# A change to a kernel

A Trainium2 kernel in raw Bass for eight cores. Each change is traced through the code before it is run; then its result is given, and at the end why.

## The inputs

From the reference program:

~~~python
kernel_name = 'mk_xattn_seq_d4_seqx_r4_b9c2e9'
~~~

The reference program's inputs, by name, type and shape, before any split over the cores:

~~~text
x: float32 [8, 256, 256]
ctx_768: float32 [8, 77, 192]
mask_BxS2_if1: int32 [8, 77]
L0_xattn_ln1_g: float32 [256]
L0_xattn_ln1_b: float32 [256]
L0_xattn_ln2_g: float32 [256]
L0_xattn_ln2_b: float32 [256]
L0_xattn_ln3_g: float32 [256]
L0_xattn_ln3_b: float32 [256]
L0_xattn_sa_wq: float32 [256, 1024]
L0_xattn_sa_wk: float32 [256, 1024]
L0_xattn_sa_wv: float32 [256, 1024]
L0_xattn_sa_wo: float32 [1024, 256]
L0_xattn_sa_bo: float32 [256]
L0_xattn_ca_wq: float32 [256, 1024]
L0_xattn_ca_wk: float32 [192, 1024]
L0_xattn_ca_wv: float32 [192, 1024]
L0_xattn_ca_wo: float32 [1024, 256]
L0_xattn_ca_bo: float32 [256]
L0_xattn_ff_w1: float32 [256, 2048]
L0_xattn_ff_b1: float32 [2048]
L0_xattn_ff_w2: float32 [1024, 256]
L0_xattn_ff_b2: float32 [256]
L1_xattn_wq1: float32 [1024, 256]
L1_xattn_wk1: float32 [1024, 256]
L1_xattn_wv1: float32 [1024, 256]
L1_xattn_wo1: float32 [256, 1024]
L1_xattn_bo1: float32 [256]
L1_xattn_wq2: float32 [1024, 256]
L1_xattn_wk2: float32 [1024, 192]
L1_xattn_wv2: float32 [1024, 192]
L1_xattn_wo2: float32 [256, 1024]
L1_xattn_bo2: float32 [256]
L1_xattn_w_geglu: float32 [2048, 256]
L1_xattn_b_geglu: float32 [2048]
L1_xattn_w_ffout: float32 [256, 1024]
L1_xattn_b_ffout: float32 [256]
L1_xattn_ln1_g: float32 [256]
L1_xattn_ln1_b: float32 [256]
L1_xattn_ln2_g: float32 [256]
L1_xattn_ln2_b: float32 [256]
L1_xattn_ln3_g: float32 [256]
L1_xattn_ln3_b: float32 [256]
L2_xattn_Wq: float32 [256, 2048]
L2_xattn_Wk: float32 [192, 2048]
L2_xattn_Wv: float32 [192, 2048]
L2_xattn_Wo: float32 [2048, 256]
L2_xattn_gamma: float32 [256]
L2_xattn_beta: float32 [256]
L3_xattn_ln1_g: float32 [256]
L3_xattn_ln1_b: float32 [256]
L3_xattn_ln2_g: float32 [256]
L3_xattn_ln2_b: float32 [256]
L3_xattn_ln3_g: float32 [256]
L3_xattn_ln3_b: float32 [256]
L3_xattn_Wq1: float32 [256, 1024]
L3_xattn_Wk1: float32 [256, 1024]
L3_xattn_Wv1: float32 [256, 1024]
L3_xattn_Wo1: float32 [1024, 256]
L3_xattn_bo1: float32 [256]
L3_xattn_Wq2: float32 [256, 1024]
L3_xattn_Wk2: float32 [192, 1024]
L3_xattn_Wv2: float32 [192, 1024]
L3_xattn_Wo2: float32 [1024, 256]
L3_xattn_bo2: float32 [256]
L3_xattn_Wff1: float32 [256, 2048]
L3_xattn_bff1: float32 [2048]
L3_xattn_Wff2: float32 [1024, 256]
L3_xattn_bff2: float32 [256]
~~~

## The kernel

This version passes the check below. Parts that the changes do not touch are left out, as marked.

~~~python
import numpy as np
import concourse.bass as bass
from concourse import mybir
F32 = mybir.dt.float32
F32R = mybir.dt.float32r
I32 = mybir.dt.int32
ALU = mybir.AluOpType
ACT = mybir.ActivationFunctionType
AX = mybir.AxisListType
P = 128
NCORES = 8
SEQ, DM = 256, 256
NKEY, DCTX = 77, 192
KEYP = NKEY + 1
HEADS, DH = 16, 64
DATT = HEADS * DH
SCALE = DH ** -0.5
PAIRS = HEADS // 2
DFF = 4 * DM
FFT = DFF // P
MHEADS, MDH = 8, 256
MPAIRS = MHEADS // 2
MSCALE = MDH ** -0.5
JT = SEQ // P
KT = DM // P
CROWS, CT = 96, DCTX // 96
CHUNK = 1024
NSLOT = 12
NSTAGE = 5
NWHOLE = 6
EPS = 1e-5
MASKED = 2.0 ** 127
BLOCKS = 3
PHASES = [("self", 0), ("cross", 0), ("ff", 0), ("self", 1), ("cross", 1), ("ff", 1), ("masked", 0),
          ("self", 2), ("cross", 2), ("ff", 2)]
MASKED_PHASE = 6
EARLY_CONTEXT = MASKED_PHASE + 2
FOLD_AFTER = {1: 0, 2: 1, 4: 2, 5: 3}
FOLD_NAMES = ("MK", "MQ", "MV", "MO")
CHUNKS_OF = {
# ... lines 41 to 45 left out
CONTEXT = ["K0", "V0", "K1", "V1"]
SPLIT_NAMES = [(_g, _n) for _g, (_kind, _) in enumerate(PHASES) for _n in CHUNKS_OF[_kind]]
WHOLE_NAMES = []
# ... lines 49 to 53 left out
WHOLE_AFTER = {7: 6, 20: 1, 22: 2, 23: 1, 25: 1, 26: 3, 31: 4, 39: 3, 40: 1, 44: 3, 48: 3}
STREAM = []
# ... lines 56 to 59 left out
INDEX = {key: i for i, key in enumerate(STREAM)}
NCHUNKS = len(STREAM)
WHOLE = [INDEX[key] for key in WHOLE_NAMES]
SPLIT = [INDEX[key] for key in SPLIT_NAMES]
NTH = {i: n for part in (WHOLE, SPLIT) for n, i in enumerate(part)}
BY_VECTOR = SPLIT[0:3]
BY_POOL = SPLIT[3:]
SPLIT_BY = [18, 22, 27, 36, 40, 45, 48, 54, 54, 54]
def rows_of(i):
    g, name = STREAM[i]
    return CROWS if name[:2] in ("MK", "MV") or (PHASES[g][0] == "cross" and name[0] in "KV") else P
def build(nc, x_in, w_in, ctx_in, mask_in, ln_in, ffb_in, bias_in, mln_in, out):
    def sem(name):
        return nc.alloc_semaphore(name)
    def sb(name, shape, dtype=F32):
        return nc.alloc_sbuf_tensor(name, shape, dtype)
    def ps(name):
        return nc.alloc_psum_tensor(name, [P, 512], F32)
    X = sb("X", [P, JT, DM])
    W = sb("W", [P, NSLOT, 2, CHUNK], F32R)
# ... lines 80 to 98 left out
    V = sb("V", [P, JT, HEADS, DH])
    mv_ = V[0:KEYP, :, :, :].rearrange("p j i d -> p (j i d)")
    Vc = sb("Vc", [NKEY, HEADS, DH])
# ... lines 102 to 105 left out
    oTh, oTl = sb("oTh", [P, 2, SEQ], F32R), sb("oTl", [P, 2, SEQ], F32R)
# ... lines 107 to 114 left out
    bankQ, bankO, bankM, bankA = ps("Q"), ps("O_ps"), ps("M"), ps("A")
# ... lines 116 to 140 left out
    xhat_ready, xT_ready, hT32_ready, hTh_ready, hT_ready = (
        sem("xhat_ready"), sem("xT_ready"), sem("hT32_ready"), sem("hTh_ready"), sem("hT_ready"))
    fold_ready, fold_done = sem("fold_ready"), sem("fold_done")
    S = {}
# ... lines 145 to 152 left out
        S[kind] = {n: sem(f"{kind}_{n}") for n in names.split()}
    went_on = {nc.gpsimd.engine: sem("pool_went_on"), nc.vector.engine: sem("dve_went_on")}
    def after(eng, semaphore, count):
        if count > 0:
            eng.wait_ge(semaphore, count)
    def hold(eng, semaphore, count):
        eng.wait_ge(semaphore, count)
        eng.sem_inc(went_on[eng.engine], 1)
    def norms(g):
        return sum(PHASES[i][0] != "masked" for i in range(g + 1))
# ... lines 163 to 175 left out
    def split_of(i):
        return (vector_split, 2 * BY_VECTOR.index(i) + 2) if i in BY_VECTOR else (pool_split, BY_POOL.index(i) + 1)
    def high(i):
        return W[0:rows_of(i), NTH[i] % NSLOT, 0, :]
    def low(i):
        return W[0:rows_of(i), NTH[i] % NSLOT, 1, :]
    def staged(i):
        return stage[0:rows_of(i), NTH[i] % NSTAGE, :]
    def stage_arrival(i):
        return stage_loaded[NTH[i] % NSTAGE], 16 * (NTH[i] // NSTAGE + 1)
    def whole(i):
        return W32[0:rows_of(i), NTH[i] % NWHOLE, :]
    def arrive(pe, g, name):
        i = INDEX[g, name]
        if i in WHOLE:
            pe.wait_ge(whole_loaded[NTH[i] % NWHOLE], 16 * (NTH[i] // NWHOLE + 1))
        else:
            pe.wait_ge(*split_of(i))
    def w_tile(g, name, lo, n):
        i = INDEX[g, name]
        return high(i)[:, lo:lo + n], low(i)[:, lo:lo + n]
    def whole_tile(g, name, lo, n):
        return whole(INDEX[g, name])[:, lo:lo + n]
    def product(o, lhs, rhs, start, stop, **kw):
        nc.tensor.matmul(o, lhs[0], rhs[0], start=start, stop=False, **kw)
        nc.tensor.matmul(o, lhs[0], rhs[1], start=False, stop=False, **kw)
        return nc.tensor.matmul(o, lhs[1], rhs[0], start=False, stop=stop, **kw)
    def product_early(pe, terms, late, high_there, low_there, starts=(0,), between=lambda: None):
        low_passes = []
        for n, (o, lhs, rhs, _) in enumerate(terms):
            if n < len(high_there):
                pe.wait_ge(*high_there[n])
            nc.tensor.matmul(o, lhs[0], rhs[0], start=(n in starts), stop=False, skip_group_check=True)
            nc.tensor.matmul(o, *((lhs[1], rhs[0]) if late else (lhs[0], rhs[1])), start=False, stop=False,
                             skip_group_check=True)
        between()
        for n, (o, lhs, rhs, last) in enumerate(terms):
            if n < len(low_there):
                pe.wait_ge(*low_there[n])
            low_passes.append(nc.tensor.matmul(o, *((lhs[0], rhs[1]) if late else (lhs[1], rhs[0])), start=False,
                                               stop=last, skip_group_check=True))
        return low_passes
    hT = [(hTh[:, k, :], hTl[:, k, :]) for k in range(KT)]
    def hT_there(g):
        return [[(semaphore, KT * (norms(g) - 1) + k + 1) for k in range(KT)] for semaphore in (hTh_ready, hT_ready)]
    def hT_tokens(j):
        return [(hTh[:, k, j * P:(j + 1) * P], hTl[:, k, j * P:(j + 1) * P]) for k in range(KT)]
    def turnbank(g):
        return bankM, bankT[1]
    def wholebank(g):
        bank = bankQ if PHASES[g][0] == "ff" else bankT[0]
        return bank[:, :].rearrange("p (k t) -> p k t", k=KT)
    def pe_turn_x(pe, g):
        masked = PHASES[g][0] == "masked"
        source = X if masked else xhat
        for j in range(JT):
            if masked:
                pe.wait_ge(x_done, JT * (g - 1) + j + 1)
            else:
                pe.wait_ge(xhat_ready, JT * (norms(g) - 1) + j + 1)
            for k in range(KT):
                t = nc.tensor.transpose(turnbank(g)[k][:, j * P:(j + 1) * P], source[:, j, k * P:(k + 1) * P],
                                        ident[:, :])
                if j == JT - 1:
                    t.then_inc(xT_ready, 1)
    def weigh_pair(pe, s, p, bank, heads, keys, values, there):
        for k, v in enumerate(values):
            for hh in range(2):
                if k == 0 and hh < len(there):
                    pe.wait_ge(*there[hh])
                m = nc.tensor.matmul(bank[hh * DH:(hh + 1) * DH, 0:SEQ], v[:, 2 * p + hh, :],
                                     probT[0:keys, heads[hh][0], heads[hh][1] + k * SEQ:heads[hh][1] + (k + 1) * SEQ],
                                     start=(k == 0), stop=(k == len(values) - 1), skip_group_check=True)
        m.then_inc(s["o_ready"], 1)
    def o_project(pe, s, g, r, p):
        if p % 4 == 0:
            arrive(pe, g, f"O{p // 4}")
        if p == 0:
            after(pe, x_done, JT * g)
        rhs = w_tile(g, f"O{p // 4}", (p % 4) * DM, DM)
        terms = [(accum[:, j, :], [o[:, p % 2, j * P:(j + 1) * P] for o in (oTh, oTl)], rhs, p == PAIRS - 1)
                 for j in range(JT)]
        product_early(pe, terms, 0, [(s["o_high"], PAIRS * r + p + 1)], [(s["o_split"], PAIRS * r + p + 1)],
                      starts=(0,) if p == 0 else ())[-1].then_inc(s["o_step"], 1)
    def pe_self(pe, g):
        s, r = S["self"], PHASES[g][1]
        def qk(p):
            if p % 2 == 0:
                arrive(pe, g, f"QK{p // 2}")
            if p > 0:
                pe.wait_ge(s["qk_copied"], PAIRS * r + p)
            if p == 0:
                after(pe, fold_done, folded_before(g) - 1)
                if g + 1 == EARLY_CONTEXT:
                    pe.wait_ge(S["cross"]["k_copied"], 2 * r + 1)
            terms = [(bankQ[:, half * SEQ:(half + 1) * SEQ],
                      w_tile(g, f"QK{p // 2}", half * 512 + k * 256 + (p % 2) * P, P), hT[k], k == KT - 1)
                     for k in range(KT) for half in range(2)]
            there = [[signal for signal in part for half in range(2)] for part in hT_there(g)] if p == 0 else ((), ())
            product_early(pe, terms, 1, *there)[-1].then_inc(s["qk_ready"], 1)
        def values(n):
            half, j = n // 2, n % 2
            if j == 0:
                arrive(pe, g, f"V{half}")
            if n == 2 and g + 1 == EARLY_CONTEXT:
                pe.wait_ge(S["cross"]["k_copied"], 2 * r + 2)
            if n == 3:
                after(pe, fold_done, folded_before(g))
            for k in range(KT):
                m = product(valuebank[n][:, :], hT_tokens(j)[k], w_tile(g, f"V{half}", k * 512, 512),
                            start=(k == 0), stop=(k == KT - 1))
            m.then_inc(s["v_ready"], 1)
        def scores(p):
            pe.wait_ge(s["qk_copied"], PAIRS * r + p + 1)
            if p == 0:
                after(pe, fold_done, folded_before(g))
                if g + 1 == EARLY_CONTEXT:
                    pe.wait_ge(S["cross"]["v_copied"], 2 * r + 2)
            else:
                pe.wait_ge(s["p_norm"], HEADS * r + 2 * p - 1)
            u = p % 2
            halves_ = [slice(0, DH), slice(DH, 2 * DH)]
            for j in range(JT):
                for hh, i in enumerate(halves_):
                    m = nc.tensor.matmul(headbank[(2 * p + hh) % 3][:, j * SEQ:(j + 1) * SEQ], qkT[i, u, j * P:(j + 1) * P],
                                         qkT[i, u, SEQ:2 * SEQ], start=True, stop=True)
            m.then_inc(s["s_ready"], 1)
        def turn(h):
            pe.wait_ge(s["p_norm"], HEADS * r + h + 1)
            if h < 2:
                pe.wait_ge(s[("v_by_act", "v_by_dve")[h]], 2 * r + 1)
            else:
                pe.wait_ge(s[("pT_by_act", "pT_by_dve")[h % 2]], PAIRS * r + h // 2)
            for k in range(JT):
                for j in range(JT):
                    t = nc.tensor.transpose(bankT[h % 2][:, k * SEQ + j * P:k * SEQ + (j + 1) * P],
                                            prob[:, h % 2, j * SEQ + k * P:j * SEQ + (k + 1) * P],
                                            ident[:, :])
            t.then_inc(s["pT_ready"], 1)
        def weigh(p):
            after(pe, s["o_split"], PAIRS * r + p)
            if p == 0:
                pe.wait_ge(s["v_by_act"], 2 * r + 2)
                pe.wait_ge(s["v_by_dve"], 2 * r + 2)
            there = [(s[n], PAIRS * r + p + 1) for n in ("pT_by_act", "pT_by_dve")]
            weigh_pair(pe, s, p, bankO, [(0, 0), (1, 0)], P, [V[:, j, :, :] for j in range(JT)], there)
# ... lines 322 to 328 left out
        for p in range(PAIRS):
# ... lines 330 to 335 left out
            if p + 2 < PAIRS:
                qk(p + 2)
            elif p + 2 == PAIRS and g + 1 != EARLY_CONTEXT:
                cross_keys(pe, g + 1, 0)
            if p >= 1 and p != PAIRS - 2:
                o_project(pe, s, g, r, p - 1)
            weigh(p)
        o_project(pe, s, g, r, PAIRS - 1)
        if g + 1 != EARLY_CONTEXT:
            cross_values(pe, g + 1, 0)
            cross_keys(pe, g + 1, 1)
        pe_turn_x(pe, g + 1)
    def cross_keys(pe, g, half):
        s, r = S["cross"], PHASES[g][1]
        arrive(pe, g, f"K{half}")
        if r == 0 and half == 0:
            pe.wait_ge(ctx_loaded, 16)
            pe.wait_ge(ctx_padded, 1)
        for i in range(4):
            for c in range(CT):
                m = nc.tensor.matmul(keybank[half][:, i * KEYP:(i + 1) * KEYP],
                                     whole_tile(g, f"K{half}", c * 512 + i * P, P), ctx[:, c, :],
                                     start=(c == 0), stop=(c == CT - 1))
        m.then_inc(s["k_ready"], 1)
    def cross_valuebank(g, half):
        return bankS[1] if half == 0 else bankS[0] if g == EARLY_CONTEXT else bankA
    def cross_values(pe, g, half):
        s, r = S["cross"], PHASES[g][1]
        arrive(pe, g, f"V{half}")
        for c in range(CT):
            m = nc.tensor.matmul(cross_valuebank(g, half)[0:NKEY, :], ctx[:, c, 0:NKEY],
                                 whole_tile(g, f"V{half}", c * 512, 512), start=(c == 0), stop=(c == CT - 1))
        m.then_inc(s["v_ready"], 1)
    def pe_cross(pe, g):
        s, r = S["cross"], PHASES[g][1]
        def query(p):
            if p % 4 == 0:
                arrive(pe, g, f"Q{p // 4}")
            after(pe, s["q_copied"], PAIRS * r + p - 1)
            terms = [(query_bank(p), w_tile(g, f"Q{p // 4}", k * 512 + (p % 4) * P, P), hT[k], k == KT - 1)
                     for k in range(KT)]
            low = product_early(pe, terms, 1, *(hT_there(g) if p == 0 else ((), ())))
            low[-1].then_inc(s["q_ready"], 1)
        def scores(p):
            if p in (0, PAIRS // 2):
                pe.wait_ge(s["k_copied"], 2 * r + 1 + p // (PAIRS // 2))
            if p >= 2:
                pe.wait_ge(s["p_norm"], PAIRS * r + p - 1)
            if p == 1:
                pe.wait_ge(s["v_copied"], 2 * r + 1)
            u = p % 2
            pe.wait_ge(s["q_copied"], PAIRS * r + p + 1)
            for j in range(JT):
                m = nc.tensor.matmul(bankS[u][:, j * 2 * KEYP:(j + 1) * 2 * KEYP], qkT[:, u, j * P:(j + 1) * P],
                                     kT[:, p, :, :].rearrange("p e c -> p (e c)"), start=True, stop=True)
            m.then_inc(s["s_ready"], 1)
        def turn(p):
            pe.wait_ge(s["p_norm"], PAIRS * r + p + 1)
            if p >= 2:
                pe.wait_ge(s["pT_copied"], PAIRS * r + p - 1)
            turn_quad(p % 2, bankT[p % 2]).then_inc(s["pT_ready"], 1)
        def weigh(p):
            after(pe, s["o_split"], PAIRS * r + p)
            if p == 0:
                pe.wait_ge(s["v_copied"], 2 * r + 2)
                pe.wait_ge(s["k_copied"], 2 * r + 2)
            weigh_pair(pe, s, p, bankO, [(p % 2, 0), (p % 2, SEQ)], NKEY, [Vc[:, :, :]], [(s["pT_copied"], PAIRS * r + p + 1)])
        query(0)
        query(1)
        scores(0)
        query(2)
        scores(1)
        if g != EARLY_CONTEXT:
            pe.wait_ge(x_done, JT * g)
            cross_values(pe, g, 1)
        for p in range(PAIRS):
            turn(p)
            if p + 3 < PAIRS:
                query(p + 3)
            if p == PAIRS - 4:
                scores(PAIRS - 2)
            if 2 <= p != PAIRS - 2:
                o_project(pe, s, g, r, p - 2)
            if p >= 1:
                weigh(p - 1)
            if p == PAIRS - 2:
                o_project(pe, s, g, r, p - 2)
            if p + 2 < PAIRS - 2:
                scores(p + 2)
            elif p == PAIRS - 4:
                scores(PAIRS - 1)
            if p == PAIRS - 3 and g in FOLD_AFTER:
                fold_unit(pe, g, 0)
        weigh(PAIRS - 1)
        o_project(pe, s, g, r, PAIRS - 2)
        o_project(pe, s, g, r, PAIRS - 1)
        pe_fold(pe, g)
    def query_bank(p):
        return qkbank[p % 2][:, 0:SEQ]
    def turn_quad(u, bank):
        for j in range(JT):
            for hh in range(2):
                i, o = 2 * j + hh, quad_of(j, hh)
                t = nc.tensor.transpose(bank[0:NKEY, o * P:(o + 1) * P], prob[:, u, i * NKEY:(i + 1) * NKEY], ident[:, :])
        return t
    def folded_before(g):
        return MPAIRS * sum(i < g for i in FOLD_AFTER)
    def fold_bank(g, u):
        return foldbank["last" if g + 1 == MASKED_PHASE else PHASES[g][0]][u]
    def fold_unit(pe, g, u):
        stage_ = FOLD_AFTER[g]
        name = f"{FOLD_NAMES[stage_]}{u}"
        arrive(pe, g, name)
        bank = fold_bank(g, u)
        if bank is bankA:
            pe.wait_ge(x_done, JT * (g + 1))
        if stage_ > 0 and stage_ != 2:
            pe.wait_ge(fold_done, MPAIRS * (stage_ - 1) + u + 1)
        if stage_ in (0, 2):
            for i in range(4):
                for c in range(CT):
                    m = nc.tensor.matmul(bank[:, i * KEYP:(i + 1) * KEYP], whole_tile(g, name, c * 512 + i * P, P),
                                         ctx[:, c, :], start=(c == 0), stop=(c == CT - 1))
        elif stage_ == 1:
            for k in range(KT):
                for hh in range(2):
                    i = 2 * k + hh
                    for d in range(2):
                        m = nc.tensor.matmul(bank[:, i * KEYP:(i + 1) * KEYP],
                                             whole_tile(g, name, (2 * hh + d) * DM + k * P, P),
                                             foldT[:, 4 * u + 2 * hh + d, :], start=(d == 0), stop=(d == 1))
        else:
            for hh in range(2):
                for d in range(2):
                    m = nc.tensor.matmul(bank[0:KEYP, hh * DM:(hh + 1) * DM], foldT[:, 4 * u + 2 * hh + d, :],
                                         whole_tile(g, name, (2 * hh + d) * DM, DM), start=(d == 0), stop=(d == 1))
        m.then_inc(fold_ready, 1)
    def pe_fold(pe, g):
        if g in FOLD_AFTER:
            for u in range(1, MPAIRS):
                fold_unit(pe, g, u)
        if g + 1 < len(PHASES):
            pe_turn_x(pe, g + 1)
    def pe_ff(pe, g):
        s, r = S["ff"], PHASES[g][1]
        def up(i):
            if i % 2 == 0:
                arrive(pe, g, f"GA{i // 2}")
            after(pe, s["f_split"], FFT * r + i - 2)
            if i < 2:
                after(pe, fold_done, folded_before(g) - 1 + i)
            terms = [(bank[i % 3][:, 0:SEQ], w_tile(g, f"GA{i // 2}", half * 512 + k * 256 + (i % 2) * P, P), hT[k],
                      k == KT - 1) for half, bank in enumerate((gatebank, upbank)) for k in range(KT)]
            if i == 0:
                low = product_early(pe, terms, 1, *hT_there(g), starts=(0, KT))
# ... lines 491 to 494 left out
        def down(i):
            if i % 4 == 0:
                arrive(pe, g, f"D{i // 4}")
            if i == 0:
                after(pe, x_done, JT * g)
            rhs = w_tile(g, f"D{i // 4}", (i % 4) * DM, DM)
            terms = [(accum[:, j, :], [f[:, i % 2, j * P:(j + 1) * P] for f in (qkh, qkl)], rhs, i == FFT - 1)
                     for j in range(JT)]
            product_early(pe, terms, 0, [(s["f_high"], FFT * r + i + 1)], [(s["f_split"], FFT * r + i + 1)],
                          starts=(0,) if i == 0 else ())[-1].then_inc(s["f_step"], 1)
        up(0)
        up(1)
# ... lines 507 to 514 left out
    def pe_masked(pe, g):
        s = S["masked"]
        def scores(u):
            if u == 0:
                pe.wait_ge(fold_done, MPAIRS * 2)
                pe.wait_ge(mask_ready, 3)
            if u >= 2:
                pe.wait_ge(fold_done, MPAIRS * 3 + 2)
            for j in range(JT):
                o = scorebank[u][:, j * 2 * KEYP:(j + 1) * 2 * KEYP]
                for k in range(KT):
                    if u == 0 and j == 0:
                        pe.wait_ge((xT_by_act, xT_by_dve)[k], 1)
                    nc.tensor.matmul(o, xT[:, k, j * P:(j + 1) * P],
                                     mkT[:, 4 * u + 2 * k:4 * u + 2 * k + 2, :].rearrange("p i c -> p (i c)"),
                                     start=(j == 0 and k == 0), stop=False, skip_group_check=True)
                m = nc.tensor.matmul(o, ones[:, :], maskrow[:, :, :].rearrange("p e c -> p (e c)"), start=False, stop=True,
                                     skip_group_check=True)
            m.then_inc(s["s_ready"], 1)
        def turn(u):
            pe.wait_ge(s["p_norm"], u + 1)
            if u == 1:
                pe.wait_ge(xT_by_dve, 1)
            after(pe, s["pT_copied"], u - 1)
            turn_quad(u % 2, maskedbank[u % 2]).then_inc(s["pT_ready"], 1)
        def weigh(u):
            if u == 0:
                pe.wait_ge(fold_done, MPAIRS * 4)
            pe.wait_ge(s["pT_copied"], u + 1)
            for j in range(JT):
                for hh in range(2):
                    i = quad_of(j, hh)
                    m = nc.tensor.matmul(accum[:, j, :], probT[0:NKEY, u % 2, i * P:(i + 1) * P],
                                         mv_[0:NKEY, (2 * u + hh) * MDH:(2 * u + hh + 1) * MDH],
                                         start=(u == 0 and j == 0 and hh == 0), stop=(u == MPAIRS - 1 and hh == 1),
                                         skip_group_check=True)
            m.then_inc(s["o_step"], 1)
        scores(0)
        scores(1)
# ... lines 554 to 565 left out
        pe_turn_x(pe, g + 1)
    def copy(o, i):
        return nc.scalar.activation(o, i, ACT.Copy)
    def act_split(act, i, halves_=range(2)):
        for half in halves_:
            if half == 0:
                act.wait_ge(*stage_arrival(i))
            part = slice(half * CHUNK // 2, (half + 1) * CHUNK // 2)
            copy(high(i)[:, part], staged(i)[:, part]).then_inc(vector_high, 1)
    def act_hT_high(act, g):
        for k in range(KT):
            act.wait_ge(xT_ready, KT * g + k + 1)
            source = turnbank(g)[k][:, 0:SEQ]
            if k > 0:
                act.wait_ge(hT32_ready, KT * (norms(g) - 1) + 1)
            gain, offset = gain_of(g, k)
            i = nc.scalar.activation(hTh[:, k, :], source, ACT.Identity, scale=gain, bias=offset)
            i.then_inc(hTh_ready, 1)
    def act_x_copy(act, g):
        act.wait_ge(xT_ready, KT * g + 1)
        copy(xT[:, 0, :], turnbank(g)[0][:, 0:SEQ]).then_inc(xT_by_act, 1)
    def act_o_high(act, s, r, p, bank=bankO):
        act.wait_ge(s["o_ready"], PAIRS * r + p + 1)
        after(act, s["o_step"], PAIRS * r + p - 1)
        copy(oTh[:, p % 2, :], bank[:, 0:SEQ]).then_inc(s["o_high"], 1)
    def act_bias(act, g):
        n = norms(g) + 1
        if PHASES[g][0] != "masked" and n < norms(len(PHASES) - 1):
            after(act, xb_done, n - 1)
            act.dma_start(bias[:, n % 2, :], bias_in[n:n + 1, :].partition_broadcast(P)).then_inc(bias_loaded[n % 2], 16)
    def act_k_copy(act, r, half):
        s = S["cross"]
        if half == 0:
            act.wait_ge(keys_zeroed, 1)
        act.wait_ge(s["k_ready"], 2 * r + half + 1)
        for e in range(2):
            i = copy(*key_columns(half, e))
        i.then_inc(s["k_copied"], 1)
    def act_cross_v(act, g, half):
        s, r = S["cross"], PHASES[g][1]
        act.wait_ge(s["v_ready"], 2 * r + half + 1)
        copy(Vc[:, 8 * half:8 * half + 8, :], bank_pairs(cross_valuebank(g, half), NKEY)).then_inc(s["v_copied"], 1)
    def act_self(act, g):
        s, r = S["self"], PHASES[g][1]
        c = S["cross"]
        def qk_copy(p):
            act.wait_ge(s["qk_ready"], PAIRS * r + p + 1)
            after(act, s["s_ready"], PAIRS * r + p - 1)
            nc.scalar.activation(qkT[:, p % 2, 0:SEQ], bankQ[:, 0:SEQ], ACT.Copy, scale=SCALE)
            copy(qkT[:, p % 2, SEQ:512], bankQ[:, SEQ:512]).then_inc(s["qk_copied"], 1)
        def v_copy(n):
            half, j = n // 2, n % 2
            act.wait_ge(s["v_ready"], 4 * r + n + 1)
            copy(value_columns(P, j, half), bank_pairs(valuebank[n], P)).then_inc(s["v_by_act"], 1)
        def exps(h):
            act.wait_ge(s["max_ready"], HEADS * r + h + 1)
            u, hh = h // 2 % 2, h % 2
            bank = headbank[h % 3]
            for j in range(JT):
                e = nc.scalar.activation(bank[:, j * SEQ:(j + 1) * SEQ],
                                         bank[:, j * SEQ:(j + 1) * SEQ], ACT.Exp,
                                         bias=negmax[:, hh, j:j + 1], accum_out=sums[:, u, 2 * hh + j:2 * hh + j + 1])
            e.then_inc(s["exp_done"], 1)
        def pT_copy(h):
            act.wait_ge(s["pT_ready"], HEADS * r + h + 1)
            after(act, s["o_ready"], PAIRS * r + h // 2)
            copy(probT[:, h % 2, :], bankT[h % 2][:, :]).then_inc(s["pT_by_act"], 1)
        qk_copy(0)
        if g == 0:
            act_split(act, BY_VECTOR[2])
        v_copy(0)
        exps(0)
        qk_copy(1)
        exps(1)
        v_copy(2)
        for p in range(PAIRS):
            pT_copy(2 * p)
            if p + 1 < PAIRS:
                exps(2 * p + 2)
            if p + 2 < PAIRS:
                qk_copy(p + 2)
            if p + 1 < PAIRS:
                exps(2 * p + 3)
            if p + 2 == PAIRS and g + 1 != EARLY_CONTEXT:
                act_k_copy(act, r, 0)
            act_o_high(act, s, r, p)
        if g + 1 != EARLY_CONTEXT:
            act_cross_v(act, g + 1, 0)
        act_hT_high(act, g + 1)
        if g + 1 != EARLY_CONTEXT:
            act_k_copy(act, r, 1)
        act_bias(act, g)
    def value_columns(keys, j, half):
        return V[0:keys, j, 8 * half:8 * half + 8, :]
    def bank_pairs(bank, keys):
        return bank[0:keys, :].rearrange("p (i d) -> p i d", i=8)
    def key_columns(half, e):
        rows_ = slice(e * DH, (e + 1) * DH)
        return (kT[rows_, half * 4:(half + 1) * 4, e, :],
                keybank[half][rows_, 0:4 * KEYP].rearrange("p (i c) -> p i c", i=4))
    def act_cross(act, g):
        s, r = S["cross"], PHASES[g][1]
        def q_copy(p):
            act.wait_ge(s["q_ready"], PAIRS * r + p + 1)
            after(act, s["s_ready"], PAIRS * r + p - 1)
            nc.scalar.activation(qkT[:, p % 2, 0:SEQ], query_bank(p), ACT.Copy, scale=SCALE)\
                .then_inc(s["q_copied"], 1)
        def exps(p):
            act.wait_ge(s["max_ready"], PAIRS * r + p + 1)
            for j in range(JT):
                e = exp_tiles(p % 2, bankS[p % 2], j)
            e.then_inc(s["exp_done"], 1)
        q_copy(0)
        q_copy(1)
        exps(0)
        q_copy(2)
        exps(1)
        for p in range(PAIRS):
            if p == PAIRS - 3:
                exps(p + 1)
            if p == 0:
                if g != EARLY_CONTEXT:
                    act_cross_v(act, g, 1)
            elif p < PAIRS - 3:
                exps(p + 1)
            if p + 3 < PAIRS:
                q_copy(p + 3)
            if p >= 1:
                act_o_high(act, s, r, p - 1)
            if p == PAIRS - 3:
                exps(p + 2)
        act_fold(act, g, lambda: act_o_high(act, s, r, PAIRS - 1), ACT.Gelu)
        act_bias(act, g)
    def exp_tiles(u, bank, j):
        for hh in range(2):
            i = 2 * j + hh
            scores = bank[:, i * KEYP:i * KEYP + NKEY]
            e = nc.scalar.activation(scores, scores, ACT.Exp, bias=negmax[:, u, i:i + 1], accum_out=sums[:, u, i:i + 1])
        return e
    def quad_of(j, hh):
        return 2 * hh + j
    def act_fold(act, g, before_last=lambda: None, table=None):
        def load_table():
            if table is not None:
                nc.scalar.activation(warm[:, 1:2], warm[:, 0:1], table)
        def fold_copy(u):
            stage_ = FOLD_AFTER[g]
            act.wait_ge(fold_ready, MPAIRS * stage_ + u + 1)
            source = fold_bank(g, u)
            if stage_ == 3:
                i = copy(mv_[:, 512 * u:512 * (u + 1)], source[0:KEYP, :])
            else:
                i = nc.scalar.activation((mkT if stage_ == 1 else foldT)[:, 4 * u:4 * u + 4, :],
                                         source[:, 0:4 * KEYP].rearrange("p (i c) -> p i c", i=4), ACT.Copy,
                                         scale=MSCALE if stage_ == 1 else 1.0)
            i.then_inc(fold_done, 1)
        folds = g in FOLD_AFTER
        if folds:
            fold_copy(0)
        before_last()
        load_table()
        if folds:
            fold_copy(1)
            fold_copy(2)
        if g + 1 == MASKED_PHASE:
            act_x_copy(act, g + 1)
        elif g + 1 < len(PHASES):
            act_hT_high(act, g + 1)
        if folds:
            fold_copy(3)
    def act_ff(act, g):
        s, r = S["ff"], PHASES[g][1]
        if r == 0:
            act.wait_ge(consts_loaded, 32)
        def gelu(i):
            act.wait_ge(s["g_ready"], FFT * r + i + 1)
            after(act, s["f_ready"], FFT * r + i - 1)
            nc.scalar.activation(prob[:, i % 2, 0:SEQ], gatebank[i % 3][:, 0:SEQ], ACT.Gelu,
                                 bias=ffb[:, r, FFT + i:FFT + i + 1]).then_inc(s["gelu_done"], 1)
        def f_high(i):
            act.wait_ge(s["f_ready"], FFT * r + i + 1)
            after(act, s["f_step"], FFT * r + i - 1)
            copy(qkh[:, i % 2, 0:SEQ], upbank[i % 3][:, 0:SEQ]).then_inc(s["f_high"], 1)
        for i in range(FFT):
            gelu(i)
            f_high(i)
        act_fold(act, g, table=ACT.Exp if g + 1 < len(PHASES) else None)
        act_bias(act, g)
    def act_masked(act, g):
        s = S["masked"]
        def exps(u):
            act.wait_ge(s["max_ready"], u + 1)
            for j in range(JT):
                e = exp_tiles(u % 2, scorebank[u], j)
            e.then_inc(s["exp_done"], 1)
        for u in range(MPAIRS):
            exps(u)
        act_k_copy(act, BLOCKS - 1, 0)
        act_cross_v(act, EARLY_CONTEXT, 0)
        act_cross_v(act, EARLY_CONTEXT, 1)
        act_k_copy(act, BLOCKS - 1, 1)
        act_hT_high(act, g + 1)
    def minus(o, a, high_):
        return nc.vector.tensor_tensor(o, a, high_.bitcast(F32), ALU.subtract)
    def dve_split(dve, i, halves_=range(2)):
        for half in halves_:
            dve.wait_ge(vector_high, 2 * BY_VECTOR.index(i) + half + 1)
            part = slice(half * CHUNK // 2, (half + 1) * CHUNK // 2)
            minus(low(i)[:, part], staged(i)[:, part], high(i)[:, part]).then_inc(vector_split, 1)
    def dve_stats(dve, n, written):
        for j in range(JT):
            hold(dve, *written(j))
            nc.vector.bn_stats(bnst[:, j, :], X[:, j, :]).then_inc(bn_ready, 1)
        for j in range(JT):
            hold(dve, bn_ready, JT * n + j + 1)
            nc.vector.bn_aggr(mv[:, j, :], bnst[:, j, :]).then_inc(ln_stats, 1)
        dve.wait_ge(ln_stats, JT * (n + 1))
        nc.vector.tensor_scalar(veps[:, :], mv[:, :, 1], EPS, None, ALU.add).then_inc(ln_eps, 1)
    def dve_xhat(dve, g):
        dve.wait_ge(rstd_ready, g + 1)
        for j in range(JT):
            nc.vector.tensor_scalar(xhat[:, j, :], X[:, j, :], mv[:, j, 0:1], rstd[:, j:j + 1],
                                    ALU.subtract, ALU.mult).then_inc(xhat_ready, 1)
    def gain_of(g, k):
        kind, blk = PHASES[g]
        row = blk * 3 + ("self", "cross", "ff").index(kind)
        return lnT[:, 0, row, k:k + 1], lnT[:, 1, row, k:k + 1]
    def gain_of(g, k):
        kind, blk = PHASES[g]
        row = blk * 3 + ("self", "cross", "ff").index(kind)
        return lnT[:, 0, row, k:k + 1], lnT[:, 1, row, k:k + 1]
    def dve_hT_low(dve, g):
# ... lines 798 to 806 left out
        for k in range(KT):
            dve.wait_ge(hTh_ready, KT * (norms(g) - 1) + k + 1)
            minus(hTl[:, k, :], hT32[:, k, :], hTh[:, k, :]).then_inc(hT_ready, 1)
    def dve_norm_into(dve, g):
        if PHASES[g][0] == "masked":
            dve.wait_ge(xT_ready, KT * (g + 1))
            nc.vector.tensor_copy(xT[:, 1, :], turnbank(g)[1][:, 0:SEQ]).then_inc(xT_by_dve, 1)
        else:
            dve_stats(dve, g, lambda j: (x_done, JT * (g - 1) + j + 1))
            dve_xhat(dve, g)
            dve_hT_low(dve, g)
    def dve_mask(dve):
        dve.wait_ge(consts_loaded, 32)
        for e in range(2):
            i = nc.vector.tensor_scalar(mask32[:, e, 0:NKEY], maskint[:, :], 0.0, 1.0, ALU.not_equal, ALU.subtract)
        i.then_inc(mask_ready, 1)
        dve.wait_ge(mask_ready, 1)
        nc.vector.tensor_scalar(maskrow[:, :, :], mask32[:, :, :], MASKED, None, ALU.mult).then_inc(mask_ready, 1)
        nc.vector.tensor_copy(ones[:, :], ones32[:, :]).then_inc(mask_ready, 1)
    def dve_o_low(dve, s, r, p, bank=bankO):
        dve.wait_ge(s["o_high"], PAIRS * r + p + 1)
        minus(oTl[:, p % 2, :], bank[:, 0:SEQ], oTh[:, p % 2, :]).then_inc(s["o_split"], 1)
    def dve_residual(dve, g, step, count):
        dve.wait_ge(step, count)
        dve.wait_ge(xb_done, norms(g))
        for j in range(JT):
            nc.vector.tensor_tensor(X[:, j, :], accum[:, j, :], X[:, j, :], ALU.add).then_inc(x_done, 1)
    def dve_self(dve, g):
        s, r = S["self"], PHASES[g][1]
        c = S["cross"]
        def maxima(h):
            dve.wait_ge(s["s_ready"], PAIRS * r + h // 2 + 1)
            nc.vector.tensor_reduce(negmax[:, h % 2, 0:JT], headbank[h % 3][:, :].rearrange("p (j k) -> p j k", j=JT),
                                    AX.X, ALU.max, negate=True).then_inc(s["max_ready"], 1)
        def v_copy(n):
            half, j = n // 2, n % 2
            dve.wait_ge(s["v_ready"], 4 * r + n + 1)
            nc.vector.tensor_copy(value_columns(P, j, half), bank_pairs(valuebank[n], P)).then_inc(s["v_by_dve"], 1)
        def normalise(h):
            u, at = h // 2 % 2, slice(2 * (h % 2), 2 * (h % 2) + 2)
            dve.wait_ge(s["exp_done"], HEADS * r + h + 1)
            nc.vector.reciprocal(rsum[:, u, at], sums[:, u, at]).then_inc(s["sum_inv"], 1)
            dve.wait_ge(s["sum_inv"], HEADS * r + h + 1)
            after(dve, s["pT_ready"], HEADS * r + h - 1)
            nc.vector.tensor_tensor(prob[:, h % 2, :].rearrange("p (j k) -> p j k", j=JT),
                                    headbank[h % 3][:, :].rearrange("p (j k) -> p j k", j=JT),
                                    rsum[:, u, at].unsqueeze(2).broadcast_to([P, JT, SEQ]), ALU.mult)\
                .then_inc(s["p_norm"], 1)
        def pT_copy(h):
            dve.wait_ge(s["pT_ready"], HEADS * r + h + 1)
            after(dve, s["o_ready"], PAIRS * r + h // 2)
            nc.vector.tensor_copy(probT[:, h % 2, :], bankT[h % 2][:, :]).then_inc(s["pT_by_dve"], 1)
        if g == 0:
            dve_split(dve, BY_VECTOR[2])
        v_copy(1)
        maxima(0)
        maxima(1)
        normalise(0)
        v_copy(3)
        for p in range(PAIRS):
            normalise(2 * p + 1)
            if p > 0:
                dve_o_low(dve, s, r, p - 1)
            if p + 1 < PAIRS:
                maxima(2 * p + 2)
                maxima(2 * p + 3)
            pT_copy(2 * p + 1)
            if p + 1 < PAIRS:
                normalise(2 * p + 2)
        dve_o_low(dve, s, r, PAIRS - 1)
        dve_residual(dve, g, s["o_step"], PAIRS * (r + 1))
        dve_stats(dve, g + 1, lambda j: (x_done, JT * g + j + 1))
        dve_xhat(dve, g + 1)
        dve_hT_low(dve, g + 1)
        if g == 0:
            dve_mask(dve)
    def quad(u):
        return prob[:, u, 0:4 * NKEY].rearrange("p (i k) -> p i k", i=4)
    def bank_quad(bank):
        return bank[:, 0:4 * KEYP].rearrange("p (i k) -> p i k", i=4)[:, :, 0:NKEY]
    def dve_cross(dve, g):
        s, r = S["cross"], PHASES[g][1]
        def maxima(p):
            dve.wait_ge(s["s_ready"], PAIRS * r + p + 1)
            nc.vector.tensor_reduce(negmax[:, p % 2, :], bank_quad(bankS[p % 2]), AX.X, ALU.max, negate=True)\
                .then_inc(s["max_ready"], 1)
        def pT_copy(p):
            after(dve, s["o_ready"], PAIRS * r + p - 1)
            pT_copy_quad(dve, s, PAIRS * r, p, bankT[p % 2])
        def normalise(p):
            after(dve, s["pT_ready"], PAIRS * r + p - 1)
            normalise_quad(dve, s, PAIRS * r, p, bankS[p % 2])
        maxima(0)
        maxima(1)
        normalise(0)
        normalise(1)
        for p in range(PAIRS):
            if 1 < p < PAIRS - 3:
                maxima(p + 1)
            if p == PAIRS - 3:
                maxima(p + 2)
                normalise(p + 1)
            pT_copy(p)
            if p == 0:
                maxima(2)
            elif p < PAIRS - 3:
                normalise(p + 1)
            if p == PAIRS - 4:
                maxima(p + 2)
            if p >= 1:
                dve_o_low(dve, s, r, p - 1)
            if p == PAIRS - 3:
                normalise(p + 2)
        dve_o_low(dve, s, r, PAIRS - 1)
        dve_residual(dve, g, s["o_step"], PAIRS * (r + 1))
        dve_norm_into(dve, g + 1)
    def normalise_quad(dve, s, done, p, bank):
        dve.wait_ge(s["exp_done"], done + p + 1)
        nc.vector.reciprocal(rsum[:, p % 2, :], sums[:, p % 2, :]).then_inc(s["sum_inv"], 1)
        dve.wait_ge(s["sum_inv"], done + p + 1)
        nc.vector.tensor_tensor(quad(p % 2), bank_quad(bank), rsum[:, p % 2, :].unsqueeze(2).broadcast_to([P, 4, NKEY]),
                                ALU.mult).then_inc(s["p_norm"], 1)
    def pT_copy_quad(dve, s, done, p, bank):
        dve.wait_ge(s["pT_ready"], done + p + 1)
        nc.vector.tensor_copy(probT[0:NKEY, p % 2, :], bank[0:NKEY, :]).then_inc(s["pT_copied"], 1)
    def dve_ff(dve, g):
        s, r = S["ff"], PHASES[g][1]
        def gate(i):
            dve.wait_ge(s["a_ready"], FFT * r + i + 1)
            dve.wait_ge(s["gelu_done"], FFT * r + i + 1)
            a = upbank[i % 3][:, 0:SEQ]
            nc.vector.scalar_tensor_tensor(a, a, ffb[:, r, i:i + 1], prob[:, i % 2, 0:SEQ], ALU.add, ALU.mult)\
                .then_inc(s["f_ready"], 1)
        def f_low(i):
            dve.wait_ge(s["f_high"], FFT * r + i + 1)
            minus(qkl[:, i % 2, 0:SEQ], upbank[i % 3][:, 0:SEQ], qkh[:, i % 2, 0:SEQ]).then_inc(s["f_split"], 1)
        for i in range(FFT):
            gate(i)
            f_low(i)
        dve_residual(dve, g, s["f_step"], FFT * (r + 1))
        if g + 1 < len(PHASES):
            dve_norm_into(dve, g + 1)
    def dve_masked(dve, g):
        s = S["masked"]
        def maxima(u):
            dve.wait_ge(s["s_ready"], u + 1)
            if u >= 2:
                dve.wait_ge(s["exp_done"], u - 1)
            nc.vector.tensor_reduce(negmax[:, u % 2, :], bank_quad(scorebank[u]), AX.X, ALU.max, negate=True)\
                .then_inc(s["max_ready"], 1)
        def normalise(u):
            after(dve, s["pT_ready"], u - 1)
            normalise_quad(dve, s, 0, u, scorebank[u])
        def pT_copy(u):
            after(dve, s["o_step"], u - 1)
            pT_copy_quad(dve, s, 0, u, maskedbank[u % 2])
        maxima(0)
        maxima(1)
        normalise(0)
        maxima(2)
        normalise(1)
        for u in range(MPAIRS):
            pT_copy(u)
            if u == 0:
                maxima(3)
            if u + 2 < MPAIRS:
                normalise(u + 2)
        dve.wait_ge(s["o_step"], MPAIRS)
        for j in range(JT):
            nc.vector.tensor_tensor(X[:, j, :], accum[:, j, :], X[:, j, :], ALU.add).then_inc(s["r_ready"], 1)
        dve_stats(dve, g, lambda j: (s["r_ready"], j + 1))
        dve.wait_ge(mln_loaded, 32)
        for j in range(JT):
# ... lines 980 to 990 left out
    def pool_rsqrt(pool, g):
        hold(pool, ln_eps, g + 1)
        nc.gpsimd.tensor_tensor(rstd[:, :], veps[:, :], halves[:, :], ALU.pow).then_inc(rstd_ready, 1)
    def pool_bias(pool, g):
        n = norms(g) - 1
        hold(pool, xhat_ready, JT * (n + 1))
        hold(pool, bias_loaded[n % 2], 16 * (n // 2 + 1))
        nc.gpsimd.tensor_tensor(X[:, :, :], X[:, :, :], bias[:, n % 2:n % 2 + 1, :].broadcast_to([P, JT, DM]), ALU.add)\
            .then_inc(xb_done, 1)
    def pool_stream(pool, chunks, between):
        def high_load(i):
            n = BY_POOL.index(i)
            pool.wait_ge(*stage_arrival(i))
            if NTH[i] >= NSLOT:
                pool.wait_ge(*released(SPLIT[NTH[i] - NSLOT]))
            pool.dma_start(high(i), staged(i)).then_inc(high_loaded[n % NSTAGE], 16)
# ... lines 1007 to 1016 left out
    def pool_between(pool, g):
        kind = PHASES[g][0]
        if kind != "masked":
            pool_bias(pool, g)
    PE = {"self": pe_self, "cross": pe_cross, "ff": pe_ff, "masked": pe_masked}
    ACTE = {"self": act_self, "cross": act_cross, "ff": act_ff, "masked": act_masked}
    DVE = {"self": dve_self, "cross": dve_cross, "ff": dve_ff, "masked": dve_masked}
    x_tiles = x_in.rearrange("(t p) d -> p t d", p=P)
    out_tiles = out.rearrange("(t p) d -> p t d", p=P)
    with nc.Block() as block:
# ... lines 1027 to 1051 left out
        def _(pool):
# ... lines 1053 to 1055 left out
            nc.gpsimd.memset(mask32[:, :, :], 0.0).then_inc(consts_made, 1)
            nc.gpsimd.memset(ctx[:, :, NKEY:KEYP], 0.0).then_inc(ctx_padded, 1)
            nc.gpsimd.memset(kT[:, :, :, :], 0.0).then_inc(keys_zeroed, 1)
            pool.wait_ge(consts_made, 2)
# ... lines 1060 to 1070 left out
        def _(act):
            act.dma_start(X[:, 1, :], x_tiles[:, 1, :]).then_inc(x_loaded[1], 16)
            act.dma_start(lnT[:, :, :, :], ln_in).then_inc(ln_loaded, 16)
            act.dma_start(ctx[:, :, 0:NKEY], ctx_in).then_inc(ctx_loaded, 16)
            act.wait_ge(warm_made, 1)
            nc.scalar.activation(warm[:, 1:2], warm[:, 0:1], ACT.Exp)
            act_split(act, BY_VECTOR[0])
            act.wait_ge(ln_loaded, 16)
            act_hT_high(act, 0)
            act_split(act, BY_VECTOR[1])
            for g, (kind, _) in enumerate(PHASES):
                ACTE[kind](act, g)
        @block.vector
        def _(dve):
            nc.vector.memset(warm[:, :], 0.0).then_inc(warm_made, 1)
            dve_stats(dve, 0, lambda j: (x_loaded[j], 16))
            dve_xhat(dve, 0)
            dve_split(dve, BY_VECTOR[0])
            dve.wait_ge(ln_loaded, 16)
            dve_hT_low(dve, 0)
            dve_split(dve, BY_VECTOR[1])
            for g, (kind, _) in enumerate(PHASES):
                DVE[kind](dve, g)
        @block.tensor
        def _(pe):
            pe.wait_ge(consts_made, 3)
            pe_turn_x(pe, 0)
            for g, (kind, _) in enumerate(PHASES):
                PE[kind](pe, g)
def side_by_side(parts):
    c = np.concatenate(parts, axis=1)
    return np.concatenate([c, c[:P - len(c)]]) if len(c) < P else c
def chunks_of_phase(kind, w):
    def cols(m, rows, lo, n):
        return [m[k:k + rows, lo:lo + n] for k in range(0, len(m), rows)]
    def tall(m, n):
        return side_by_side([m[P * (4 * n + i):P * (4 * n + i + 1)] for i in range(4)])
# ... lines 1108 to 1132 left out
def kernel(**inputs):
# ... lines 1134 to 1165 left out
    args = [nc.dram_tensor(n, per_core[0][n].shape, mybir.dt.from_np(per_core[0][n].dtype), kind="ExternalInput").ap()
            for n in order]
    out = nc.dram_tensor("out", (SEQ, DM), F32, kind="ExternalOutput").ap()
# ... lines 1169 to 1172 left out
~~~

## The check

Each version is built for the chip and then run in the instruction-level simulator with its race detector on. The run must end, and the outputs must be finite and agree with the reference within bounds. A version can fail by a data race, a semaphore race, a deadlock, NaN or inf, wrong values, a read of memory that it has not written, or a refusal by the build. The simulator fills memory that was never written with NaN and refuses most reads of bytes that still belong to an earlier tile.

## Change 1, to the kernel above

~~~diff
--- before.py
+++ after.py
@@ -238,12 +238,12 @@
                                         ident[:, :])
                 if j == JT - 1:
                     t.then_inc(xT_ready, 1)
-    def weigh_pair(pe, s, p, bank, heads, keys, values, there):
+    def weigh_pair(pe, s, p, bank, heads, keys, values, there, at=0):
         for k, v in enumerate(values):
             for hh in range(2):
                 if k == 0 and hh < len(there):
                     pe.wait_ge(*there[hh])
-                m = nc.tensor.matmul(bank[hh * DH:(hh + 1) * DH, 0:SEQ], v[:, 2 * p + hh, :],
+                m = nc.tensor.matmul(bank[hh * DH:(hh + 1) * DH, at:at + SEQ], v[:, 2 * p + hh, :],
                                      probT[0:keys, heads[hh][0], heads[hh][1] + k * SEQ:heads[hh][1] + (k + 1) * SEQ],
                                      start=(k == 0), stop=(k == len(values) - 1), skip_group_check=True)
         m.then_inc(s["o_ready"], 1)
@@ -395,11 +395,12 @@
                 pe.wait_ge(s["pT_copied"], PAIRS * r + p - 1)
             turn_quad(p % 2, bankT[p % 2]).then_inc(s["pT_ready"], 1)
         def weigh(p):
-            after(pe, s["o_split"], PAIRS * r + p)
+            after(pe, s["o_split"], PAIRS * r + p - p % 2)
             if p == 0:
                 pe.wait_ge(s["v_copied"], 2 * r + 2)
                 pe.wait_ge(s["k_copied"], 2 * r + 2)
-            weigh_pair(pe, s, p, bankO, [(p % 2, 0), (p % 2, SEQ)], NKEY, [Vc[:, :, :]], [(s["pT_copied"], PAIRS * r + p + 1)])
+            weigh_pair(pe, s, p, bankM if p == PAIRS - 1 else bankO, [(p % 2, 0), (p % 2, SEQ)], NKEY, [Vc[:, :, :]],
+                       [(s["pT_copied"], PAIRS * r + p + 1)], 0 if p == PAIRS - 1 else p % 2 * SEQ)
         query(0)
         query(1)
         scores(0)
@@ -408,25 +409,26 @@
         if g != EARLY_CONTEXT:
             pe.wait_ge(x_done, JT * g)
             cross_values(pe, g, 1)
-        for p in range(PAIRS):
-            turn(p)
-            if p + 3 < PAIRS:
-                query(p + 3)
-            if p == PAIRS - 4:
-                scores(PAIRS - 2)
-            if 2 <= p != PAIRS - 2:
-                o_project(pe, s, g, r, p - 2)
-            if p >= 1:
-                weigh(p - 1)
-            if p == PAIRS - 2:
-                o_project(pe, s, g, r, p - 2)
-            if p + 2 < PAIRS - 2:
-                scores(p + 2)
-            elif p == PAIRS - 4:
-                scores(PAIRS - 1)
-            if p == PAIRS - 3 and g in FOLD_AFTER:
+        query(3)
+        for a in range(0, PAIRS, 2):
+            for p in (a, a + 1):
+                if p + 2 < PAIRS:
+                    scores(p + 2)
+                turn(p)
+            for p in (a, a + 1):
+                if p + 4 < PAIRS:
+                    query(p + 4)
+            last = a + 2 == PAIRS
+            if last and g in FOLD_AFTER:
                 fold_unit(pe, g, 0)
-        weigh(PAIRS - 1)
+            for p in (a, a + 1):
+                if p >= 2:
+                    o_project(pe, s, g, r, p - 2)
+                if last:
+                    weigh(p)
+            for p in (a, a + 1):
+                if not last:
+                    weigh(p)
         o_project(pe, s, g, r, PAIRS - 2)
         o_project(pe, s, g, r, PAIRS - 1)
         pe_fold(pe, g)
@@ -675,26 +677,31 @@
             for j in range(JT):
                 e = exp_tiles(p % 2, bankS[p % 2], j)
             e.then_inc(s["exp_done"], 1)
+        def group_high(a):
+            act.wait_ge(s["o_ready"], PAIRS * r + a + 2)
+            after(act, s["o_step"], PAIRS * r + a)
+            copy(oTh[:, :, :].rearrange("p u t -> p (u t)"), bankO[:, :]).then_inc(s["o_high"], 2)
         q_copy(0)
         q_copy(1)
         exps(0)
         q_copy(2)
         exps(1)
-        for p in range(PAIRS):
-            if p == PAIRS - 3:
-                exps(p + 1)
-            if p == 0:
-                if g != EARLY_CONTEXT:
-                    act_cross_v(act, g, 1)
-            elif p < PAIRS - 3:
-                exps(p + 1)
-            if p + 3 < PAIRS:
-                q_copy(p + 3)
-            if p >= 1:
-                act_o_high(act, s, r, p - 1)
-            if p == PAIRS - 3:
-                exps(p + 2)
-        act_fold(act, g, lambda: act_o_high(act, s, r, PAIRS - 1), ACT.Gelu)
+        if g != EARLY_CONTEXT:
+            act_cross_v(act, g, 1)
+        q_copy(3)
+        for a in range(0, PAIRS, 2):
+            for p in (a, a + 1):
+                if p + 2 < PAIRS:
+                    exps(p + 2)
+            for p in (a, a + 1):
+                if p + 4 < PAIRS:
+                    q_copy(p + 4)
+            if a + 2 < PAIRS:
+                group_high(a)
+        def last_high():
+            act_o_high(act, s, r, PAIRS - 2)
+            act_o_high(act, s, r, PAIRS - 1, bankM)
+        act_fold(act, g, last_high, ACT.Gelu)
         act_bias(act, g)
     def exp_tiles(u, bank, j):
         for hh in range(2):
@@ -896,28 +903,27 @@
         def normalise(p):
             after(dve, s["pT_ready"], PAIRS * r + p - 1)
             normalise_quad(dve, s, PAIRS * r, p, bankS[p % 2])
+        def group_low(a):
+            dve.wait_ge(s["o_high"], PAIRS * r + a + 2)
+            minus(oTl[:, :, :].rearrange("p u t -> p (u t)"), bankO[:, :], oTh[:, :, :].rearrange("p u t -> p (u t)"))                .then_inc(s["o_split"], 2)
         maxima(0)
         maxima(1)
         normalise(0)
         normalise(1)
-        for p in range(PAIRS):
-            if 1 < p < PAIRS - 3:
-                maxima(p + 1)
-            if p == PAIRS - 3:
-                maxima(p + 2)
-                normalise(p + 1)
-            pT_copy(p)
-            if p == 0:
-                maxima(2)
-            elif p < PAIRS - 3:
-                normalise(p + 1)
-            if p == PAIRS - 4:
-                maxima(p + 2)
-            if p >= 1:
-                dve_o_low(dve, s, r, p - 1)
-            if p == PAIRS - 3:
-                normalise(p + 2)
-        dve_o_low(dve, s, r, PAIRS - 1)
+        for a in range(0, PAIRS, 2):
+            if a + 2 < PAIRS:
+                maxima(a + 2)
+            if a > 0:
+                group_low(a - 2)
+            pT_copy(a)
+            if a + 3 < PAIRS:
+                maxima(a + 3)
+            pT_copy(a + 1)
+            for p in (a + 2, a + 3):
+                if p < PAIRS:
+                    normalise(p)
+        dve_o_low(dve, s, r, PAIRS - 2)
+        dve_o_low(dve, s, r, PAIRS - 1, bankM)
         dve_residual(dve, g, s["o_step"], PAIRS * (r + 1))
         dve_norm_into(dve, g + 1)
     def normalise_quad(dve, s, done, p, bank):
~~~

### Trace

1. The hunks in order.
 - `weigh_pair` gains `at`, the start column in its PSUM bank.
 - Cross `weigh` waits for `o_split` at `p - p % 2`. It writes `bankO` columns 0 or 256, and `bankM` column 0 for p=7.
 - `pe_cross` handles pairs in groups of two, with `query(3)` before the loop.
 - `act_cross` gets `group_high`, a 512-column copy with `o_high` +2, and `last_high` for pairs 6 and 7.
 - `dve_cross` gets `group_low` with `o_split` +2, reorders maxima, pT_copy and normalise, and ends with two `dve_o_low`, the second from `bankM`.

2. `weigh_pair`. The default `at=0` keeps self unchanged. For p=1 the output is `bank[.., 256:512]`, which ends exactly at the 2 KiB bank. Does `start=True` for p=1 damage pair 0 in columns 0:256? `Vc` is one value, so each matmul both starts and stops. The Trainium skill's PSUM page says `first_mm` clears bits, not data. Nothing accumulates on these columns afterwards, so pair 0 stays intact.

3. `bankO` reuse. `weigh(0)` and `weigh(1)` wait for `o_split` at 8r. `group_high(0)` waits `o_ready` 8r+2, so ACT reads only after both writes. `group_low(0)` waits `o_high` 8r+2 and then raises `o_split` to 8r+2. `weigh(2)` and `weigh(3)` both wait for 8r+2, and `weigh(4)` and `weigh(5)` for 8r+4. `weigh(6)` waits for 8r+6. No writer shares the bank with a reader.

4. Counts with +2. Groups 0, 2, 4 bring `o_high` and `o_split` to 8r+6; pairs 6 and 7 add one each, giving 8r+8. `o_project(0)` waits for 1 and passes at 2, when both halves exist. `o_project(6)` waits for 7, which is raised by pair 6's own copy. The totals match `PAIRS * (r + 1)`. Is an increment of 2 legal on a compute engine? The skill's overview gives compute increments as 1, while Bass allows 1 without printing a bound. `then_inc` does take a count; no printed line refuses 2, but this leaves some risk.

5. `oTh` and `oTl` reuse. `group_high(2)` waits `o_step` 8r+2, so projections 0 and 1 have read both slots. `group_low(2)` follows through `o_high`. `act_o_high(6)` waits `o_step` 8r+5 (`o_project(4)` read slot 0), and `act_o_high(7)` waits 8r+6. The `oTl` writes inherit these waits.

6. PE, first trip.
 - `query(3)` needs `q_copied` 2, given by ACT before `exps(0)`.
 - `scores(2)` needs `p_norm` 1 and `q_copied` 3; `turn(0)` needs `p_norm` 1.
 - `scores(3)` needs `p_norm` 2 and `q_copied` 4; ACT's `q_copy(3)` needs `s_ready` 2, from `scores(1)`.
 - `turn(1)`, `query(4)` (`q_copied` 3) and `query(5)` (4) follow, then `weigh(0)` and `weigh(1)`.
 DVE meanwhile runs `maxima(2)`, `pT_copy(0)`, `maxima(3)`, `pT_copy(1)`, the same order in which PE yields scores 2, turn 0, scores 3, turn 1. ACT's `exps(2)` and `exps(3)` need only those maxima. `q_copy(4)` and `q_copy(5)` need the queries just issued and `s_ready` 3 and 4.

7. A middle trip, a=2. `scores(4)` needs `p_norm` 3, from `normalise(2)` at the end of DVE's first trip, plus `k_copied`. DVE's `maxima(4)` precedes `group_low(0)`; PE issues `scores(4)` before `o_project(0)`, so no cycle forms. `pT_copy(2)` waits `o_ready` 1, from a weigh of the previous trip. `weigh(2)` needs `pT_copied` 3 and `o_split` 2, both within reach. At a=4, `scores(6)` and `scores(7)` need `q_copied` 7 and 8, supplied in ACT's a=2 trip before `group_high(2)`.

8. The last trip, a=6. `turn(6)` and `turn(7)` need `p_norm` 7 and 8. DVE makes those at the end of a=4 from `exps(6)` and `exps(7)`, which precede `group_high(4)`. DVE then runs `group_low(4)`, which needs `o_ready` 6 through ACT, from weighs PE issued at a=4. `o_project(4)`, `weigh(6)`, `o_project(5)`, `weigh(7)` follow. Can ACT stall PE in `fold_copy(0)`? `fold_unit` 0 stands before `o_project(4)` and depends on none of the later outputs, so ACT proceeds to `last_high`. No cycle.

9. Softmax scratch. `maxima(2)` overwrites `negmax` slot 0 after `normalise(0)` waited `exp_done` 1. `exps(2)` overwrites `sums` slot 0 only after `max_ready` 3, behind the awaited reciprocal. `normalise(2)` writes `prob` slot 0 after `pT_ready` 1. `scores(2)` overwrites `bankS[0]` after `p_norm` 1. `pT_copy(7)` waits `o_ready` 6, so `weigh(5)` has read its `probT` slot. `turn(2)` waits `pT_copied` 1.

10. `bankA`. `cross_values` half 1 still waits `x_done`; `o_project(0)` comes after `weigh(0)`, which waits `v_copied` 2r+2. The value copy therefore precedes accumulation.

11. `bankM` for pair 7. The `qkbank`, `keybank` and `foldbank` definitions lie in left-out lines. If `bankM` is a query bank, its last query user is copied before `scores(7)` passes `q_copied` 8, and `weigh(7)` follows through `p_norm` and `pT_copied` 8. `pe_turn_x` writes `bankM` only after `o_project(7)` waited `o_split` 8, so both reads are over. What if `bankM` is the fold bank of unit 0? Then `weigh(7)` would overwrite it without a `fold_done` wait, in g=1 and g=4. The printed lines do not say which bank unit 0 has. Units 1 to 3 come after `o_project(7)` and cannot meet this use. This is the one unresolved place.

12. Operands and removed waits. `oTh[:, :, :]` merges to 512 contiguous columns, equal to `bankO[:, :]`. `minus` reads one PSUM and one SBUF input, both from partition 0, and `bitcast` applies to a view as elsewhere. The weight chunks keep their `arrive` calls: Q1 at `query(4)`, O0 at `o_project(0)`, O1 at `o_project(4)`. The fold still precedes `o_project(4)`, as before. `released` is left out, but the semaphores' counts and meaning are kept.

13. Weighing. Group ordering, final totals and engine orders agree, and no value of an earlier pair is lost. The riskiest new access is `weigh(7)` into `bankM`: its query use is closed by `pe.wait_ge(s["q_copied"], PAIRS * r + p + 1)` in `scores(7)`. A hidden sharing with fold unit 0 would make it a data race, and the +2 increments carry a smaller build risk. The forecast is a pass.

Verdict before the run: it passes the check (chance of passing: 79 in 100).

### Result

The version passed the check. It also gave the right result on a Trainium2 chip.

## Why change 1 passed

A near version failed with a data race:

~~~text
PsumBankConflict: PSUM bank conflict (core 0): DVE WRITE(Q) and the earlier Activation READ(Q) both use PSUM bank 4, partitions 0-31, and nothing orders them: the earlier instruction is Activation instruction #133 and engine DVE is only synchronized with Activation instructions through #132.
Prior Instruction I-845 : ACT Activation wait:S[fold_ready]>=1 out=[dt.float32@foldT_set:[[1248, 128], [1, 312]]] in=[dt.float32@Q_set:[[512, 128], [1, 312]], 0, 1, 0] func=ActivationFunctionType.Copy  update:S[fold_done]++1
[cut]
~~~

From that version to this one:

~~~diff
--- before.py
+++ after.py
@@ -420,4 +420,6 @@
                     query(p + 4)
             last = a + 2 == PAIRS
+            if last and g in FOLD_AFTER:
+                fold_unit(pe, g, 0)
             for p in (a, a + 1):
                 if p >= 2:
@@ -428,6 +430,4 @@
                 if not last:
                     weigh(p)
-        if g in FOLD_AFTER:
-            fold_unit(pe, g, 0)
         o_project(pe, s, g, r, PAIRS - 2)
         o_project(pe, s, g, r, PAIRS - 1)
@@ -702,5 +702,5 @@
             act_o_high(act, s, r, PAIRS - 2)
             act_o_high(act, s, r, PAIRS - 1, bankM)
-        act_fold(act, g, ahead_of_all=last_high, table=ACT.Gelu)
+        act_fold(act, g, last_high, ACT.Gelu)
         act_bias(act, g)
     def exp_tiles(u, bank, j):
@@ -712,5 +712,5 @@
     def quad_of(j, hh):
         return 2 * hh + j
-    def act_fold(act, g, ahead_of_all=lambda: None, table=None):
+    def act_fold(act, g, before_last=lambda: None, table=None):
         def load_table():
             if table is not None:
@@ -728,7 +728,7 @@
             i.then_inc(fold_done, 1)
         folds = g in FOLD_AFTER
-        ahead_of_all()
         if folds:
             fold_copy(0)
+        before_last()
         load_table()
         if folds:
~~~

The weak place is `bankQ` as cross block 0 ends. The message shows ACT's `fold_copy(0)` reading bank Q into `foldT` after `fold_ready` reaches 1. The next phase is "ff", for which `wholebank(g)` returns `bankQ`. The conflicting DVE write is therefore likely the one in `dve_hT_low`, whose lines are partly left out.

In this version `act_fold` issues `fold_copy(0)`, then `before_last()`, which is `last_high`. Its second copy raises `o_high` to 8r+8. `dve_o_low(dve, s, r, PAIRS - 1, bankM)` waits for that count before the residual, the statistics and the next norm, so DVE is ordered after the fold's read.

In the near version `ahead_of_all()` ran before `fold_copy(0)`. The same `o_high` wait then covered only ACT work before the fold copy, matching "only synchronized with Activation instructions through #132" with the read at #133. `xT_ready` comes from PE and does not cover that copy, since `fold_unit` waits for no `fold_done` at stage 0.

The rule, from the PSUM page and the message: two engines on one bank and quadrant need an ordering. The earlier position of `fold_unit` is not what gives it.

The trace in hindsight. The forecast was right, and the group counts in steps 3 to 8 support it. The trace did not reach the place where the near version broke: step 8 looked at `fold_copy(0)` before `last_high` only for a deadlock, and no step asked which DVE write next reaches unit 0's bank; step 11 asked only about `weigh(7)`. Step 11 rested on left-out bank tables. The message settles its doubt: unit 0's cross fold reads Q, while `weigh(7)` writes `bankM`; `fold_bank` picks by phase kind, so g=4 uses the same bank as g=1. The pass also settles step 4's doubt about an increment of 2: the build accepted it, and the stated chip run was right.

To carry over. When a change moves an ACT copy that raises a semaphore past another ACT read of a PSUM bank, check which DVE write to that bank relied on that semaphore to come after the read.
